# Extra filler matmuls in the tensor engine's prologue, around the scale and energy products

A Trainium2 kernel in raw Bass, reviewed for correctness before it was run.

## The reference

~~~python
import numpy as np
import jax
import jax.numpy as jnp
def _softmax(x, axis=-1):
    return jax.nn.softmax(x, axis=axis)
def _gelu(x):
    return jax.nn.gelu(x, approximate=True)
def _silu(x):
    return jax.nn.silu(x)
def _sigmoid(x):
    return jax.nn.sigmoid(x)
def _layernorm(x, axis=-1, eps=1e-05):
    m = jnp.mean(x, axis=axis, keepdims=True)
    v = jnp.var(x, axis=axis, keepdims=True)
    return (x - m) / jnp.sqrt(v + eps)
def _scatter_add(tgt, idx, src, axis=0):
    return tgt.at[idx].add(src)
def _segment_sum(src, seg, n):
    return jax.ops.segment_sum(src, seg, n)
kernel_name = 'mk_cond_resid_d1_seqx_r4_586c96'
def setup_inputs(seed: int=0):
    np.random.seed(seed)
    _w = jnp.asarray
    def _rec_inputs():
        import jax
        import jax.numpy as jnp
        _rk = jax.random.key(seed)
        x = -0.0003929 + 0.9999 * jax.random.normal(jax.random.fold_in(_rk, 1), (128, 64, 1024), jnp.float32)
        _lenS = 64 - jax.random.randint(jax.random.fold_in(_rk, 7), (128,), 0, max(1, 64 // 4) + 1, jnp.int32)
        _lenS2 = 64 - jax.random.randint(jax.random.fold_in(_rk, 8), (128,), 0, max(1, 64 // 4) + 1, jnp.int32)
        cond_512 = 0.00782532 + 1.00527 * jax.random.normal(jax.random.fold_in(_rk, 11), (128, 128), jnp.float32)
        return (x, cond_512)
    x, cond_512 = _rec_inputs()
    def _L0_cond_setup():
        import jax, jax.numpy as jnp
        from jax import lax
        import numpy as np
        CIN, COUT, K, STYLE_DIM = (64, 64, 3, 128)
        N_LAYERS = 4
        TYPES = ('same', 'upsample', 'same', 'downsample')
        SCALE = 1.0 / float(np.sqrt(CIN * K ** 2))
        EPS = 1e-08
        _BK = np.array([1.0, 3.0, 3.0, 1.0], dtype=np.float32)
        BLUR_K = _BK / _BK.sum()
        def _blur(x, kern, pad):
            B, C, _ = x.shape
            xp = jnp.pad(x, ((0, 0), (0, 0), (pad[0], pad[1])))
            w = jnp.broadcast_to(kern.astype(x.dtype)[None, None, :], (C, 1, kern.shape[0]))
            return lax.conv_general_dilated(xp, w, (1,), 'VALID', feature_group_count=C, dimension_numbers=('NCH', 'OIH', 'NCH'))
        def _conv_same(x, w):
            p = (K - 1) // 2
            return lax.conv_general_dilated(x[None], w, (1,), [(p, p)], dimension_numbers=('NCH', 'OIH', 'NCH'))[0]
        def _conv_down(x, w):
            return lax.conv_general_dilated(x[None], w, (2,), 'VALID', dimension_numbers=('NCH', 'OIH', 'NCH'))[0]
        def _conv_up(x, w_t):
            return lax.conv_transpose(x[None], w_t, (2,), 'VALID', dimension_numbers=('NCH', 'IOH', 'NCH'), transpose_kernel=True)[0]
        def _layer(x, style, w, b, mw, mb, typ):
            s = style @ mw.T + mb
            weight = SCALE * w * s[:, None, :, None]
            demod = lax.rsqrt(jnp.sum(weight * weight, axis=(2, 3)) + EPS)
            weight = weight * demod[:, :, None, None]
            blur_k = jnp.asarray(BLUR_K)
            if typ == 'same':
                out = jax.vmap(_conv_same)(x, weight) + b[None, :, None]
            elif typ == 'upsample':
                out = jax.vmap(_conv_up)(x, weight.transpose(0, 2, 1, 3)) + b[None, :, None]
                out = _blur(out, 2.0 * blur_k, (1, 1))
            elif typ == 'downsample':
                xb = _blur(x, blur_k, (2, 2))
                out = jax.vmap(_conv_down)(xb, weight) + b[None, :, None]
            else:
                raise NotImplementedError(typ)
            return out
        key = jax.random.key(seed)
        ks = jax.random.split(key, 6)
        B, L = (16, 1024)
        return {'x': jax.random.normal(ks[0], (B, CIN, L), dtype=jnp.float32), 'style': jax.random.normal(ks[1], (B, STYLE_DIM), dtype=jnp.float32), 'weights': jax.random.normal(ks[2], (N_LAYERS, COUT, CIN, K), dtype=jnp.float32), 'biases': jax.random.normal(ks[3], (N_LAYERS, COUT), dtype=jnp.float32) * 0.1, 'mod_w': jax.random.normal(ks[4], (N_LAYERS, CIN, STYLE_DIM), dtype=jnp.float32) / np.sqrt(STYLE_DIM), 'mod_b': 1.0 + 0.1 * jax.random.normal(ks[5], (N_LAYERS, CIN), dtype=jnp.float32)}
    _L0_cond_all = _L0_cond_setup()
    _L0_cond_in = {k: v for k, v in _L0_cond_all.items() if k in ('weights', 'biases', 'mod_w', 'mod_b')}
    del _L0_cond_all
    return {'x': x, 'cond_512': cond_512, 'L0_cond_weights': _L0_cond_in['weights'], 'L0_cond_biases': _L0_cond_in['biases'], 'L0_cond_mod_w': _L0_cond_in['mod_w'], 'L0_cond_mod_b': _L0_cond_in['mod_b']}
def reference(x, cond_512, L0_cond_weights, L0_cond_biases, L0_cond_mod_w, L0_cond_mod_b):
    import jax
    import jax.numpy as jnp
    def _L0_cond_ref(x, style, weights, biases, mod_w, mod_b):
        import jax, jax.numpy as jnp
        from jax import lax
        import numpy as np
        CIN, COUT, K, STYLE_DIM = (64, 64, 3, 128)
        N_LAYERS = 4
        TYPES = ('same', 'upsample', 'same', 'downsample')
        SCALE = 1.0 / float(np.sqrt(CIN * K ** 2))
        EPS = 1e-08
        _BK = np.array([1.0, 3.0, 3.0, 1.0], dtype=np.float32)
        BLUR_K = _BK / _BK.sum()
        def _blur(x, kern, pad):
            B, C, _ = x.shape
            xp = jnp.pad(x, ((0, 0), (0, 0), (pad[0], pad[1])))
            w = jnp.broadcast_to(kern.astype(x.dtype)[None, None, :], (C, 1, kern.shape[0]))
            return lax.conv_general_dilated(xp, w, (1,), 'VALID', feature_group_count=C, dimension_numbers=('NCH', 'OIH', 'NCH'))
        def _conv_same(x, w):
            p = (K - 1) // 2
            return lax.conv_general_dilated(x[None], w, (1,), [(p, p)], dimension_numbers=('NCH', 'OIH', 'NCH'))[0]
        def _conv_down(x, w):
            return lax.conv_general_dilated(x[None], w, (2,), 'VALID', dimension_numbers=('NCH', 'OIH', 'NCH'))[0]
        def _conv_up(x, w_t):
            return lax.conv_transpose(x[None], w_t, (2,), 'VALID', dimension_numbers=('NCH', 'IOH', 'NCH'), transpose_kernel=True)[0]
        def _layer(x, style, w, b, mw, mb, typ):
            s = style @ mw.T + mb
            weight = SCALE * w * s[:, None, :, None]
            demod = lax.rsqrt(jnp.sum(weight * weight, axis=(2, 3)) + EPS)
            weight = weight * demod[:, :, None, None]
            blur_k = jnp.asarray(BLUR_K)
            if typ == 'same':
                out = jax.vmap(_conv_same)(x, weight) + b[None, :, None]
            elif typ == 'upsample':
                out = jax.vmap(_conv_up)(x, weight.transpose(0, 2, 1, 3)) + b[None, :, None]
                out = _blur(out, 2.0 * blur_k, (1, 1))
            elif typ == 'downsample':
                xb = _blur(x, blur_k, (2, 2))
                out = jax.vmap(_conv_down)(xb, weight) + b[None, :, None]
            else:
                raise NotImplementedError(typ)
            return out
        out = x
        for i, typ in enumerate(TYPES):
            out = _layer(out, style, weights[i], biases[i], mod_w[i], mod_b[i], typ)
        return out
    x = x + _L0_cond_ref(x, cond_512, L0_cond_weights, L0_cond_biases, L0_cond_mod_w, L0_cond_mod_b)
    return x
_drawn_inputs = setup_inputs
def setup_inputs(seed=0):
    import zlib
    import numpy as np
    out = dict(_drawn_inputs(seed))
    spreads = {}
    factors = {}
    for name, (base, spread) in spreads.items():
        noise = np.random.default_rng([zlib.crc32(name.encode()), seed]).standard_normal(out[name].shape)
        drawn = base * np.exp(spread * noise) if base else spread * noise
        out[name] = jnp.asarray(drawn.astype(out[name].dtype))
    for name, factor in factors.items():
        out[name] = (out[name] * factor).astype(out[name].dtype)
    return out
~~~

## The kernel before

This version passed the check below.

Parts that the change does not touch are left out, as marked.

~~~python
from contextlib import ExitStack
import concourse.bass as bass
from concourse import mybir
ALU = mybir.AluOpType
ACT = mybir.ActivationFunctionType
F32 = mybir.dt.float32
F32R = mybir.dt.float32r
B = 128
C = 64
NG = 4
NGR = B // NG
NC = NG * C
Q = 2
NQ = B // Q
H = 256
XW = H + 2
EC = 32
XR = 3
XH = 3
TR = 2
YR = 2
NP = 4
NX = 9
LAST = B - 2 * NG
JUNK = 10
EPS = 1e-8 * (C * 9)
PROLOGUE = [(0, 0), (0, 1), (0, 2), (0, 3), (0, 4), (0, 5), (0, 6), (1, 0), (1, 1)]
FIRST = [[(1, 2), (1, 3)], [(1, 4), (1, 5), (1, 6)], [(2, 0), (2, 1)], [(2, 2), (2, 3), (3, 0), (3, 1)]]
SLOTS = [[(1, 4), (1, 5), (1, 6)], [(2, 2)], [(2, 3)], [(3, 0), (3, 1)]]
S0, W0, W1, S2, W2, W3, W4 = range(7)
PARTS = [slice(S0, W1 + 1), slice(S2, W3 + 1)]
# ... lines 32 to 35 left out
ORDER = PROLOGUE + [x for b in range(B) for x in units_of(b)]
PLACE = {x: n for n, x in enumerate(ORDER)}
def build(nc, xin, xe, cw, a2, b1, q3, ed, wt2, wt, m2, m301, eye, out, oute):
    with ExitStack() as ctx:
        def sb(name, shape, dt=F32):
            return ctx.enter_context(nc.sbuf_tensor(name, shape, dt))
        def sem(name):
            return ctx.enter_context(nc.semaphore(name))
        X = sb("X", [128, XR, Q, 4, XW])
        xh = sb("xh", [128, XH, Q, 3, XW], F32R)
        xl = sb("xl", [128, XH, Q, 3, XW], F32R)
        T = sb("T", [128, TR, Q, 2, H])
        Wf = sb("Wf", [128, 7, NG, C])
        W = sb("W", [128, 2, 7, 2, NG, 2, C], F32R)
        M = sb("M", [128, 2, NG, C], F32R)
# ... lines 51 to 57 left out
        ID = sb("ID", [128, NG, C])
        A2h = sb("A2h", [128, 512], F32R)
        A2l = sb("A2l", [128, 512], F32R)
        B1h = sb("B1h", [128, 6, 2, C], F32R)
# ... lines 62 to 67 left out
        E = sb("E", [128, 4, 3, 128])
        MS = sb("MS", [128, 2 * 128 + 8])
        EYE = sb("EYE", [128, 128])
        S = sb("S", [128, 4, B])
        DD = sb("DD", [128, 4, B])
        RR = sb("RR", [128, 4, B])
# ... lines 74 to 83 left out
        XE = sb("XE", [128, B, 8])
        EP = sb("EP", [128, B, 3])
        ZE = sb("ZE", [128, EC, 7])
        Y = sb("Y", [128, EC, 12])
        U = sb("U", [128, EC, 10])
        HH = sb("HH", [128, EC, 10])
# ... lines 90 to 94 left out
        WT = Tw[0:64, 0:768].rearrange("p (l t m) -> p l t m", l=4, t=3)
        A2f = Tw[:, 768:1280]
        Cf = Tw[:, 1280:1792].rearrange("p (d m) -> p d m", d=4)
        SQ = X[0:64, XR - 1].rearrange("p q e k -> p (q e k)")[:, 0:1536].rearrange("p (l t m) -> p l t m", l=4, t=3)
        M301 = flat3(Wf, 0, 384)
        eyes = [EYE[:]] + [flat3(Wf, a, a + 128) for a in (384, 512, 640)]
        ST = MS[:, 128:256]
        BB = MS[:, 256:264].rearrange("p (k l) -> p k l", k=2)
        b1w = flat(b1s, 0, 4 * C).rearrange("p (s c) -> p s c", s=4)
        B1hw, B1lw = (t[:].rearrange("p a v b -> p (a v b)") for t in (B1h, B1l))
        XS = flat(b1s, 0, 8 * EC).rearrange("p (b n) -> p b n", n=8)
        XB = flat(b1s, 8 * EC, 15 * EC).rearrange("p (b n) -> p b n", n=7)
        Y2 = flat(RR, 0, 10 * EC).rearrange("p (b n) -> p b n", n=10)
        def psum(name):
            return ctx.enter_context(nc.psum_tensor(name, [128, 512], F32))
        pg = [psum(f"pg{i}") for i in range(NP)]
        pe_ = psum("pe")
        py = [psum(f"py{i}") for i in range(YR)]
        ps = psum("ps")
        shared = lambda b: (pg[PLACE[NGR - 1, 3] % NP] if b > LAST and b % 2 else pg[PLACE[1, 3] % NP] if b == 1 else ps)[:, 0:H]
        RP = pe_[:, 128:512].rearrange("p (l b) -> p l b", l=3)
# ... lines 116 to 138 left out
        AT = {2: 0, 0: 1, 1: 2, 3: 3}
        L = {0: 0, 1: 1, 3: 2, 2: 3}
# ... lines 141 to 231 left out
            load(2)
            sp.dma_start(XE[:], xe).then_inc(s_in["xe"], 16)
            sp.wait_ge(s_h0, 1)
            sp.wait_ge(s_l0, 1)
            sp.dma_start(r32(W[hi, 0, S0, :, pair(0), 1]), r32(W[lo, 0, S0, :, pair(0), 0])).then_inc(s_w0, 16)
            sp.dma_start(r32(W[hi, 0, W0:W1 + 1, :, pair(0), 1]), r32(W[lo, 0, W0:W1 + 1, :, pair(0), 0])).then_inc(s_w1, 16)
            sp.dma_start(r32(W[lo, 0, W1, :, pair(0), 1]), r32(W[hi, 0, W0, :, pair(0), 0])).then_inc(s_w1, 16)
            cross(0, 0)
            cross(0, 1)
            for g in range(NGR):
                n = NG // Q * g
                if n + XR < NQ:
                    load(n + XR)
                last = g + 2 == NGR
                if last:
                    last_cross(0)
                late = g + 3 == NGR
                if late:
                    cross(g + 1, 0)
                if n:
                    store(n - 1)
                if last:
                    last_cross(1)
                elif g + 1 < NGR:
                    for k in range(1 if late else 0, 3 if g else 2):
                        cross(g + 1, k)
                if n + 1 + XR < NQ:
                    load(n + 1 + XR)
                store(n)
            sp.wait_ge(s_ed, 5 * (B // EC))
            sp.dma_start(oute, EP[:]).then_inc(s_eo, 16)
            n = NQ - 1
            for k, (q, e) in enumerate(((0, slice(0, 2)), (1, 1), (1, 0))):
                sp.wait_ge(s_y, Q * n + k + 1)
                sp.dma_start(out[n * Q + q][:, e], T[:, n % TR, q, e]).then_inc(s_st[n % TR], 16)
            for i in range(TR):
                sp.wait_ge(s_st[i], 16 * (len(range(i, NQ, TR)) + (2 if i == n % TR else 0)))
            sp.wait_ge(s_eo, 16)
        @block.tensor
        def _(pe):
            def taps(b, o, e, js, onto=False, k=0):
                g, i = divmod(b, NG)
                n, q = divmod(b, Q)
                for k, (j, start, stop) in enumerate(js, k):
                    w = [W[:, g % 2, j, t, at(i)].rearrange("p r m -> p (r m)") for t in range(2)]
                    m = split_mm(pe, o, w[0], w[1], xh[:, n % XH, q, e, k:k + H], xl[:, n % XH, q, e, k:k + H], start, stop, onto)
                return m
            def conv_shared(b):
                g, i = divmod(b, NG)
                n, q = divmod(b, Q)
                if g == NGR - 1 and q == 0:
                    pe.wait_ge(s_hl, 2 * (i // Q) + 2)
                    pe.wait_ge(s_ll, 2 * (i // Q) + 2)
                    pe.wait_ge(s_wz[i // Q], 16 * 6)
                    pe.wait_ge(s_vh, 4)
                    pe.wait_ge(s_vl, 4)
                elif i == 0 or b == Q:
                    pe.wait_ge(s_wh, 3 * g + 2)
                    pe.wait_ge(s_wl, 3 * g + 2)
                    pe.wait_ge(s_w[g % 2], crossed(g))
                    if b == Q:
                        pe.wait_ge(s_vh, 3)
                        pe.wait_ge(s_wl, 3)
                if q == 0:
                    pe.wait_ge(s_xh, n + 1)
                    pe.wait_ge(s_xl, n + 1)
                pe.wait_ge(s_ae, b - 1 if b > LAST or b == 2 else b)
                taps(b, shared(b), XO, ((S0, True, False), (S2, False, False), (W4, False, True))).then_inc(s_a, 1)
            def first_shared():
                o = [shared(b) for b in range(Q)]
                pe.wait_ge(s_h0, 1)
                pe.wait_ge(s_l0, 1)
                pe.wait_ge(s_w0, 16 * 2)
                pe.wait_ge(s_xh, 1)
                pe.wait_ge(s_xl, 1)
                taps(0, o[0], XO, ((S0, True, False),))
                pe.wait_ge(s_ce, PLACE[0, 6] + 1)
                taps(1, o[1], XO, ((S0, True, False),))
                pe.wait_ge(s_h0, 2)
                pe.wait_ge(s_l0, 2)
                pe.wait_ge(s_vh, 1)
                pe.wait_ge(s_vl, 1)
                taps(0, o[0], XO, ((S2, False, False),), k=1)
                pe.wait_ge(s_vh, 2)
                pe.wait_ge(s_vl, 2)
                taps(0, o[0], XO, ((W4, False, True),), k=2).then_inc(s_a, 1)
                taps(1, o[1], XO, ((S2, False, False), (W4, False, True)), k=1).then_inc(s_a, 1)
            def conv_rest(b):
                pe.wait_ge(s_ae, b + 1)
                if b == 0:
                    pe.wait_ge(s_w1, 16 * 2)
                    pe.wait_ge(s_vl, 3)
                o = [py[b % YR][:, 0:H], py[b % YR][:, H:2 * H]]
                if b == B - 1:
                    o[0] = ps[:, 0:H]
                m = taps(b, o[1], XO1, ((W1, False, False), (W3, False, True)), True)
                if b == B - 1:
                    m.then_inc(s_p, 1)
                    pe.wait_ge(s_ae, b + 2)
                taps(b, o[0], XE0, ((W0, False, False), (W2, False, False), (W4, False, True)), True).then_inc(s_p, 1)
            def unit(g, u):
                n = PLACE[g, u]
                o = [bank(pg[n % NP], 2)[:, v] for v in range(2)]
                both = pg[n % NP][:, :]
                if (g, u) == (1, 3):
                    pe.wait_ge(s_ae, 2)
                if n >= NP:
                    h, v = ORDER[n - NP]
                    if v < 2:
                        pe.wait_ge(s_q2l, 2 * h + v + 1)
                    elif v < 4:
                        pe.wait_ge(s_gl, 3 * h + 2 * v - 3)
                    else:
                        pe.wait_ge(s_ce, n - NP + 1)
                def a_(p, d):
                    return [t[:, 256 * p + 128 * d:256 * p + 128 * d + 128] for t in (A2h, A2l)]
                def b_(o, v, p, first, last):
                    if p < 2:
                        w = [t[:, 2 * v - p + 1].rearrange("p r i -> p (r i)") for t in (B1h, B1l)]
                        return split_mm(pe, o, *w, Q2h[:, p], Q2l[:, p], first, last)
                    w = [t[:, (0, 4 * C, 7 * C)[v - 1]:(2 * C, 6 * C, 9 * C)[v - 1]] for t in (B1dh, B1dl)]
                    return lone_mm(pe, o, *w, Q2h[:, 2], first, last)
                def part(t, p):
                    return t[:, p].rearrange("p v n -> p (v n)") if isinstance(p, slice) else t[:, p]
                def c_(o, d, p, first, last, onto=False):
                    return split_mm(pe, o, Ch[:, d, :], Cl[:, d, :], part(Gh, p), part(Gl, p), first, last, onto)
                def lone_c(o, d, first, last, onto=False):
                    pe.matmul(o, Ch[:, 2 + d, :], Gh[:, 3], start=first, stop=False, skip_group_check=onto)
                    return pe.matmul(o, Cl[:, 2 + d, :], Gh[:, 3], start=False, stop=last, skip_group_check=onto)
                if u == 0:
                    pe.wait_ge(s_q3h, g + 1)
                    w, v, r, z = a_(0, 1), a_(1, 0), Q3h[:, 0], Q3h[:, 1]
                    if g == 0:
                        pe.wait_ge(s_a2, 1)
                    pe.wait_ge(s_q3l, 2 * g + 1)
                    split_mm(pe, o[0], *a_(0, 0), r, Q3l[:], True, True)
                    split_mm(pe, o[1], *w, r, Q3l[:], True, False)
                    pe.wait_ge(s_q3l, 2 * g + 2)
                    m = lone_mm(pe, o[1], *v, z, False, True)
                elif u == 1:
                    m = lone_mm(pe, o[0], *a_(1, 1), Q3h[:, 1], True, True)
                elif u == 2:
                    pe.wait_ge(s_q2h, 2 * g + 2)
                    pe.wait_ge(s_q2l, 2 * g + 2)
                    b_(o[0], 0, 0, True, False)
                    b_(o[0], 0, 1, False, True)
                    b_(o[1], 1, 0, True, False)
                    b_(o[1], 1, 1, False, False)
                    if g == 0:
                        pe.wait_ge(s_b1d, 16 * 4)
                    m = b_(o[1], 1, 2, False, True)
                elif u == 3:
                    b_(o[0], 2, 0, True, False)
                    b_(o[0], 2, 1, False, False)
                    b_(o[0], 2, 2, False, True)
                    m = b_(o[1], 3, 2, True, True)
                elif u == 4:
                    pe.wait_ge(s_gh, 2 * g + 1)
                    pe.wait_ge(s_gl, 3 * g + 1)
                    c_(both, 0, slice(0, 2), True, False, True)
                    m = c_(o[1], 1, 0, False, True, True)
                elif u == 5:
                    pe.wait_ge(s_gh, 2 * g + 2)
                    pe.wait_ge(s_gl, 3 * g + 3)
                    c_(both, 1, slice(1, 3), True, False, True)
                    c_(o[0], 0, 2, False, False, True)
                    m = lone_c(o[1], 0, False, True, True)
                else:
                    m = lone_c(o[0], 1, True, True)
                m.then_inc(s_c, 1)
            def edge(c, k):
                pe.wait_ge(s_ed, 5 * c + k + 1)
                o = lambda n: pe_[:, 0:n * EC].rearrange("p (b n) -> p b n", n=n)
                if k == 0:
                    for t in (1, 2):
                        pe.matmul(o(6), E[:, 0, t, :], XS[:, :, t:t + 6], start=t == 1, stop=False, skip_group_check=True)
                    m = pe.matmul(o(6)[:, :, 1:6], E[:, 0, 0, :], XS[:, :, 1:6], start=False, stop=True, skip_group_check=True)
                elif k == 1:
                    pe.matmul(o(6), E[:, 1, 0, :], ZE[:, :, 1:7], start=True, stop=False, skip_group_check=True)
                    pe.matmul(o(6)[:, :, 1:6], E[:, 1, 2, :], ZE[:, :, 1:6], start=False, stop=True, skip_group_check=True)
                    m = pe.matmul(pe_[:, 6 * EC:11 * EC], E[:, 1, 1, :], ZE[:, :, 1:6], start=True, stop=True)
                elif k == 2:
                    for t in (1, 2):
                        pe.matmul(o(8), E[:, 2, t, :], U[:, :, t:t + 8], start=t == 1, stop=False, skip_group_check=True)
                    m = pe.matmul(o(8)[:, :, 1:8], E[:, 2, 0, :], U[:, :, 1:8], start=False, stop=True, skip_group_check=True)
                else:
                    for t in range(3):
                        m = pe.matmul(pe_[:, 0:3 * EC], E[:, 3, t, :], XB[:, :, t:t + 5:2], start=t == 0, stop=t == 2)
                m.then_inc(s_e, 1)
            pe.wait_ge(s_j, 1)
            for _ in range(4):
                pe.matmul(py[1][:, :], A2h[:, 0:128], A2h[:, :], start=True, stop=True)
            def scale(l, w):
                return pe.matmul(scales[l], w, ST, start=True, stop=True)
            def energy(o, l):
                for t in range(3):
                    m = pe.matmul(o, SQ[:, AT[l], t], tmp[0:64, L[l], :], start=t == 0, stop=t == 2)
                return m
            pe.wait_ge(s_in["m2"], 16)
            scale(2, MS[:, 0:128]).then_inc(s_pp, 1)
            pe.matmul(py[1][:, :], A2h[:, 0:128], A2h[:, :], start=True, stop=True)
            pe.wait_ge(s_sq, 1)
            pe.wait_ge(s_ss, 1)
            energy(pe_[:, 0:128], 2).then_inc(s_pp, 1)
            pe.wait_ge(s_in["m301"], 16)
            scale(3, M301[:, 0:128]).then_inc(s_pp, 1)
            pe.wait_ge(s_in["b1"], 16)
            pe.wait_ge(s_in["eye"], 16)
            pe.wait_ge(s_ey, 1)
            for k, e in enumerate((0, 1, 2, 3, 2, 1, 0)):
                a = (k + 1) // 2 * C
                m = pe.matmul(py[0][:, a:a + 2 * C], eyes[e], b1w[:, k % 2:4:2, :], start=k == 0, stop=k == 6, skip_group_check=True)
            m.then_inc(s_pp, 1)
            scale(0, M301[:, 128:256])
            scale(1, M301[:, 256:384]).then_inc(s_pp, 1)
            for x in PROLOGUE[:2]:
                unit(*x)
            pe.wait_ge(s_sq, 2)
            pe.wait_ge(s_ss, 2)
            energy(py[1][:, 0:128], 0)
            energy(py[1][:, 128:256], 1).then_inc(s_pp, 1)
            pe.wait_ge(s_ss, 3)
            pe.wait_ge(s_b1, 1)
            energy(py[0][:, 0:128], 3).then_inc(s_pp, 1)
            pe.wait_ge(s_b1, 1)
            for x in PROLOGUE[2:4]:
                unit(*x)
            def constant(w, l):
                for t in range(3):
                    m = pe.matmul(pe_[0:64, 0:128], w(t), tmp[0:64, l, :], start=t == 0, stop=t == 2)
                m.then_inc(s_pp, 1)
            pe.wait_ge(s_in["ed"], 16)
            pe.wait_ge(s_k0, K_K1)
            constant(lambda t: E[0:64, 1, t, 0:64], 0)
            pe.wait_ge(s_cl, 1)
            for x in PROLOGUE[4:7]:
                unit(*x)
            pe.wait_ge(s_sc, SC_D)
            for i in range(JUNK):
                pe.matmul(py[i % YR][:, :], A2h[:, 0:128], A2h[:, :], start=True, stop=True)
            for x in PROLOGUE[7:]:
                unit(*x)
            first_shared()
            conv_rest(0)
            pe.wait_ge(s_sc, SC_K2)
            constant(lambda t: WT[:, AT[2], t], 3)
            for x in FIRST[0]:
                unit(*x)
            pe.wait_ge(s_sc, SC_K3)
            constant(lambda t: WT[:, AT[3], t], 2)
            conv_rest(1)
            for x in FIRST[1]:
                unit(*x)
            conv_shared(2)
            for x in FIRST[2]:
                unit(*x)
            conv_rest(2)
            conv_shared(3)
            edge(0, 0)
            for x in FIRST[3]:
                unit(*x)
            for b in range(NG, LAST):
                g, i = divmod(b, NG)
                for x in units_of(b):
                    unit(*x)
                late = units_of(b + 1)
                if not late:
                    conv_shared(b)
                conv_rest(b - 1)
                if late:
                    conv_shared(b)
                if i == 3 and g % 2 == 0:
                    edge(*divmod(g // 2, 4))
            for x in units_of(LAST):
                unit(*x)
            conv_rest(LAST - 1)
            conv_shared(LAST)
            for b in range(LAST + 1, B):
                conv_shared(b)
                conv_rest(b - 1)
                if b == B - 3:
                    edge(B // EC - 1, 3)
            conv_rest(B - 1)
        @block.scalar
        def _(act):
            act.dma_start(WT[:, 0], wt2.rearrange("p (t m) -> p t m", t=3)).then_inc(s_in["wt2"], 16)
            def x_high(n):
                act.wait_ge(s_x[n % XR], 16 * (n // XR + 1))
                act.wait_ge(s_s, n + 1)
                if n >= XH:
                    act.wait_ge(s_p, Q * (n - XH + 1))
                act.copy(xh[:, n % XH], X[:, n % XR, :, 1:4]).then_inc(s_xh, 1)
            def shared_copy(b):
                act.wait_ge(s_a, b + 1)
                if b >= YR:
                    act.wait_ge(s_y, b - YR + 1)
                act.copy(py[b % YR][:, :].rearrange("p (e k) -> p e k", e=2),
                         shared(b).unsqueeze(1).to_broadcast([128, 2, H])).then_inc(s_ae, 1)
            def result(b):
                n, q = divmod(b, Q)
                act.wait_ge(s_p, b + 1)
                if q == 0 and n >= TR:
                    act.wait_ge(s_st[n % TR], 16 * (n // TR))
                act.activation(T[:, n % TR, q].rearrange("p e k -> p (e k)"), py[b % YR][:, :], ACT.Identity,
                               bias=cv[:, col(b):col(b) + 1], scale=DD[:, L[3], col(b):col(b) + 1]).then_inc(s_y, 1)
            def q3_full(g):
                act.wait_ge(s_q3h, g)
                act.wait_ge(s_q3l, 2 * g)
                for i in range(NG):
                    m = act.mul(Q3f[:, :, of(i)], q3s[:], D32[:, g * NG + i:g * NG + i + 1])
                m.then_inc(s_q3f, 1)
            def q3_high(g):
                act.wait_ge(s_q3f, g + 1)
                if g:
                    act.wait_ge(s_c, cnt(g - 1, 1))
                act.copy(Q3h[:], Q3f[:]).then_inc(s_q3h, 1)
            def high(g, u):
                act.wait_ge(s_ce, cnt(g, u))
                k = 1 if u == 1 else 2
                src = bank(pg[PLACE[g, u] % NP], k)
                if u < 2:
                    if g:
                        act.wait_ge(s_c, cnt(g - 1, 3))
                    act.copy(Q2h[:, 2 * u:2 * u + k], src).then_inc(s_q2h, 1)
                else:
                    if g:
                        act.wait_ge(s_c, cnt(g - 1, 6))
                    act.copy(Gh[:, 2 * u - 4:2 * u - 2], src).then_inc(s_gh, 1)
            def w_high(g, k):
                if k < 2:
                    act.wait_ge(s_cd, 2 * g + k + 1)
                    if g >= 2:
                        act.wait_ge(s_p, NG * (g - 1))
                    act.copy(taps_of(g, 0, k), Wf[:, PARTS[k]]).then_inc(s_wh, 1)
                else:
                    act.wait_ge(s_ce, cnt(g, 6))
                    if g:
                        act.wait_ge(s_w[(g - 1) % 2], crossed(g - 1))
                    act.copy(M[:, 0], Wf[:, W4]).then_inc(s_wh, 1)
            def pair_high(a, k):
                s_ = (s_wh if a else s_h0)
                if k < 2:
                    act.wait_ge(s_cd, k + 1)
                    act.copy(W[:, 0, PARTS[k], 0, pair(a), 0], Wf[:, PARTS[k], pair(a)]).then_inc(s_, 1)
                else:
                    act.wait_ge(s_ce, cnt(0, 6))
                    act.copy(M[:, 0, pair(a)], Wf[:, W4, pair(a)]).then_inc(s_, 1)
            def last_high(a, k):
                act.wait_ge(s_cd, 2 * (NGR - 1) + k + 1)
                act.wait_ge(s_p, NG * (NGR - 2))
                act.copy(W[:, (NGR - 1) % 2, PARTS[k], 0, pair(a), 0], Wf[:, PARTS[k], pair(a)]).then_inc(s_hl, 1)
            def square(a, e):
                return act.activation(SQ[:, a:e].rearrange("p l t (d m) -> p (l t) d m", d=2),
                                      WT[:, a:e].rearrange("p l t m -> p (l t) m").unsqueeze(2).to_broadcast(
                                          [64, 3 * (e - a), 2, C]), ACT.Square).then_inc(s_sq, 1)
            def root(r, e):
                return act.activation(r, e, ACT.Abs_reciprocal_sqrt, bias=eps[:, 0:1]).then_inc(s_rr, 1)
            act.wait_ge(s_eps, 1)
            act.activation(RR[:, 0, 0:1], eps[:], ACT.Abs_reciprocal_sqrt)
            act.wait_ge(s_in["wt2"], 16)
            square(0, 1)
            act.wait_ge(s_in["m2"], 16)
            act.wait_ge(s_pp, PP_S2)
            act.activation(tmp[0:64, L[2]], scales[2][0:64], ACT.Square, bias=BB[0:64, 1, 2:3]).then_inc(s_ss, 1)
            act.wait_ge(s_pp, PP_E2)
            root(RR[:, L[2]], pe_[:, 0:128])
            act.wait_ge(s_in["wt"], 16)
            square(1, 4)
            act.wait_ge(s_in["a2"], 16)
            act.copy(A2h[:], A2f).then_inc(s_k0, 1)
            act.wait_ge(s_in["q3"], 16)
            act.wait_ge(s_sc, SC_D32)
            for i in range(NG):
                m = act.mul(Q3h[:, :, of(i)], q3s[:], D32[:, i:i + 1])
            m.then_inc(s_q3h, 1)
            act.wait_ge(s_pp, PP_B1)
            act.wait_ge(s_ms, 1)
            act.copy(B1hw[:, C:11 * C].rearrange("p (m h c) -> p m h c", m=5, h=2),
                     py[0][:, 0:5 * C].rearrange("p (m c) -> p m c", m=5).unsqueeze(2).to_broadcast([128, 5, 2, C])).then_inc(s_k0, 1)
            act.wait_ge(s_pp, PP_S01)
            for l in (2, 1):
                act.activation(S[:, l], scales[l], ACT.Identity, bias=BB[:, 1, l:l + 1]).then_inc(s_sa, 1)
            for l in (0, 1):
                m = act.activation(tmp[0:64, l], scales[l][0:64], ACT.Square, bias=BB[0:64, 1, l:l + 1])
            m.then_inc(s_ss, 1)
            act.activation(tmp[0:64, L[3]], S[0:64, 3], ACT.Square).then_inc(s_ss, 1)
            act.wait_ge(s_in["cw"], 16)
            act.copy(Ch[:], Cf).then_inc(s_k0, 1)
            high(0, 0)
            high(0, 1)
            act.wait_ge(s_pp, PP_E01)
            root(RR[:, 0:2], two(py[1][:, 0:256]))
            act.activation(S[:, 0], scales[0], ACT.Identity, bias=BB[:, 1, 0:1]).then_inc(s_sa, 1)
            act.wait_ge(s_pp, PP_E3)
            root(RR[:, 2], py[0][:, 0:128])
            x_high(0)
            act.wait_ge(s_k, 1)
            act.mul(tmp[:, 0], DD[:, L[1]], BB[:, 0, 0:1]).then_inc(s_k0, 1)
            high(0, 2)
            q3_high(1)
            high(0, 3)
            act.wait_ge(s_sc, SC_D)
            act.mul(b0z[:], b0z[:], BB[:, 0, 0:1]).then_inc(s_k0, 1)
            pair_high(0, 0)
            act.copy(W[lo, 0, W2, 0, pair(0), 1], Wf[hi, W1, pair(0)])
            act.wait_ge(s_h0, 1)
            act.wait_ge(s_l0, 1)
            act.dma_start(r32(W[lo, 0, S0, :, pair(0), 1]), r32(W[hi, 0, W0, :, pair(0), 0])).then_inc(s_w0, 16)
            pair_high(0, 1)
            pair_high(0, 2)
            act.copy(W[hi, 0, S2:W3 + 1, 0, pair(0), 1], Wf[lo, S2:W3 + 1, pair(0)])
            act.copy(W[lo, 0, S2, 0, pair(0), 1], Wf[hi, W4, pair(0)]).then_inc(s_vh, 1)
            act.copy(W[lo, 0, W3:W4 + 1, 0, pair(0), 1], Wf[hi, W2:W3 + 1, pair(0)])
            act.copy(W[lo, 0, W4, 0, pair(0), 0], Wf[lo, W4, pair(0)])
            act.copy(W[hi, 0, W4, 0, pair(0), 1], Wf[lo, W4, pair(0)]).then_inc(s_vh, 1)
            pair_high(1, 0)
# ... lines 648 to 733 left out
            act.wait_ge(s_y, b - YR + 1)
            act.copy(py[b % YR][:, H:2 * H], shared(b)).then_inc(s_ae, 1)
            act.copy(ps[:, 0:H], shared(b)).then_inc(s_ae, 1)
            result(B - 2)
            for k, (e, o) in enumerate(((1, py[b % YR][:, H:2 * H]), (0, ps[:, 0:H]))):
                act.wait_ge(s_p, b + 1 + k)
                act.activation(T[:, b // Q % TR, b % Q, e], o, ACT.Identity, bias=cv[:, col(b):col(b) + 1],
# ... lines 741 to 825 left out
        def _(dve):
# ... lines 827 to 962 left out
            def units_full(g):
# ... lines 964 to 970 left out
                w_low(g, 0)
            dve.memset(r32(A2h[:]), 0.0).then_inc(s_j, 1)
            for d in range(2):
                dve.memset(r32(W[hi, d, W4, :, :, 0]), 0.0)
# ... lines 975 to 986 left out
            dve.wait_ge(s_k0, K_A2)
            tt(A2l[:], A2f, r32(A2h[:]), ALU.subtract).then_inc(s_a2, 1)
            dve.wait_ge(s_q3f, 1)
            dve.wait_ge(s_q3h, 1)
# ... lines 991 to 994 left out
            tt(B1lw[:, C:11 * C].rearrange("p (m h c) -> p m h c", m=5, h=2),
               py[0][:, 0:5 * C].rearrange("p (m c) -> p m c", m=5).unsqueeze(2).to_broadcast([128, 5, 2, C]),
               r32(B1hw[:, C:11 * C]).rearrange("p (m h c) -> p m h c", m=5, h=2), ALU.subtract).then_inc(s_b1, 1)
            dve.wait_ge(s_sa, 2)
# ... lines 999 to 1005 left out
            for k in range(3):
                link(newton(k, slice(0, 2), two(py[1][:, 0:256]), RP[:, 0:2]))
            stt(out=D10c[:], in0=DD[:, L[0]], scalar=1.0 / 32.0, in1=DD[:, L[1]], op0=ALU.mult, op1=ALU.mult).then_inc(s_k, 1)
            dve.wait_ge(s_rr, 3)
            link(newton(0, 2, py[0][:, 0:128], ps[:, 256:384]))
            link(newton(1, 2, None, ps[:, 256:384]))
            dve.wait_ge(s_k, 1)
# ... lines 1013 to 1016 left out
            low(0, 3)
            stt(out=b0z[:], in0=py[1][:, 0:128], scalar=EPS, in1=DD[:, L[0]], op0=ALU.add, op1=ALU.mult)
            reached(stt(out=inv3[:], in0=py[0][:, 0:128], scalar=EPS, in1=DD[:, L[3]], op0=ALU.add, op1=ALU.mult))
            dve.wait_ge(s_sa, 3)
            full(0, 4)
# ... lines 1022 to 1121 left out
_MIX = [b // 4 * 4 + (0, 2, 1, 3)[b % 4] for b in range(B)]
def layouts(x, cond_512, w, bia, mw, mb):
    import numpy as np
    f = np.float32
    B, C, L = x.shape
# ... lines 1127 to 1164 left out
_ORDER = ["xin", "xe", "cw", "a2", "b1", "q3", "ed", "wt2", "wt", "m2", "m301", "eye"]
def kernel(x, cond_512, L0_cond_weights, L0_cond_biases, L0_cond_mod_w, L0_cond_mod_b):
# ... lines 1167 to 1173 left out
    args = [nc.dram_tensor(f"in_{n}", d[n].shape, F32, kind="ExternalInput").ap() for n in _ORDER]
    out = nc.dram_tensor("out_0", (B, 128, 2, H), F32, kind="ExternalOutput").ap()
    oute = nc.dram_tensor("out_1", (128, B, 3), F32, kind="ExternalOutput").ap()
# ... lines 1177 to 1184 left out
~~~

## The change

The tensor engine idles in the prologue while it waits for weight loads and for activations from the other engines, and its clock drops when it idles. The change puts more throwaway matmuls into those gaps: two instead of one after the layer 2 scale product, and three new ones after the layer 0 and 1 scale products. They multiply `A2h` by itself into `py[1]`, a bank whose contents are not needed yet, so no result should change and the first real units should run on a warm array.

~~~diff
--- before.py
+++ after.py
@@ -428,9 +428,10 @@
                     m = pe.matmul(o, SQ[:, AT[l], t], tmp[0:64, L[l], :], start=t == 0, stop=t == 2)
                 return m
             pe.wait_ge(s_in["m2"], 16)
             scale(2, MS[:, 0:128]).then_inc(s_pp, 1)
-            pe.matmul(py[1][:, :], A2h[:, 0:128], A2h[:, :], start=True, stop=True)
+            for _ in range(2):
+                pe.matmul(py[1][:, :], A2h[:, 0:128], A2h[:, :], start=True, stop=True)
             pe.wait_ge(s_sq, 1)
             pe.wait_ge(s_ss, 1)
             energy(pe_[:, 0:128], 2).then_inc(s_pp, 1)
             pe.wait_ge(s_in["m301"], 16)
@@ -443,8 +444,10 @@
                 m = pe.matmul(py[0][:, a:a + 2 * C], eyes[e], b1w[:, k % 2:4:2, :], start=k == 0, stop=k == 6, skip_group_check=True)
             m.then_inc(s_pp, 1)
             scale(0, M301[:, 128:256])
             scale(1, M301[:, 256:384]).then_inc(s_pp, 1)
+            for _ in range(3):
+                pe.matmul(py[1][:, :], A2h[:, 0:128], A2h[:, :], start=True, stop=True)
             for x in PROLOGUE[:2]:
                 unit(*x)
             pe.wait_ge(s_sq, 2)
             pe.wait_ge(s_ss, 2)
~~~

## The check

The check is the build for the chip, then a run in the instruction-level simulator with its race detector on. The run must end, and the outputs must be finite and agree with the reference within bounds. The ways it can end:

A. it passes
B. a data race: two accesses to the same memory (SBUF, PSUM or DRAM) that nothing orders, a PSUM bank conflict among them
C. a semaphore race: a wait that different increments can meet, or an increment or clear that is not ordered with a wait and can change what the wait sees
D. deadlock or hang: instructions wait on each other for ever, whether the build finds the cycle, the simulator stops, or the run times out
E. NaN or inf turns up in an output or on the way
F. wrong values: finite, but they differ from the reference by more than the check allows
G. a read of memory that was never written or still holds another tile's data, or an access out of bounds
H. the build refuses the kernel: no space, an operand or instruction that the hardware rules do not allow, or a check of the builder such as low-precision accumulation
I. the chip stops the program with an error

## The review, before the run

The change adds four matmuls and no semaphore operation. All semaphore counts and waits therefore stay as they were. What remains is what the new matmuls read (`A2h`) and write (`py[1]`), and where they stand.

**`A2h`, writers.** There are two. DVE zeroes it with `dve.memset(r32(A2h[:]), 0.0).then_inc(s_j, 1)`. ACT later fills it with `act.copy(A2h[:], A2f).then_inc(s_k0, 1)`.

**First site, one matmul becomes two.** PE has passed `pe.wait_ge(s_j, 1)`, so the memset is done. PE then issues `energy(pe_[:, 0:128], 2).then_inc(s_pp, 1)`. ACT waits `act.wait_ge(s_pp, PP_E2)` before `root(RR[:, L[2]], ...)`, and only later copies `A2h`. Matmuls complete in program order, so the second filler has finished reading before that increment. Safe.

**Second site, three new matmuls.** They follow `scale(1, M301[:, 256:384]).then_inc(s_pp, 1)` and precede `unit(0, 0)`. At this point ACT is released from `PP_E2` and is working through:
- `root`
- `act.wait_ge(s_in["wt"], 16)` and `square(1, 4)`
- `act.wait_ge(s_in["a2"], 16)`
- the copy into `A2h`

Write before read would need PE to have waited on something that follows the copy. Since `PP_E2`, PE has waited on `s_in["m301"]`, `s_in["b1"]`, `s_in["eye"]` and `s_ey`. The first three are input loads.

`s_ey` announces the scaled identities. Its increment is in omitted code, but no ACT instruction between the start of its block and the copy raises it. DVE first looks at the copy at `dve.wait_ge(s_k0, K_A2)`, then makes `A2l` and raises `s_a2`. The identities have no reason to come after that.

Read before write would need ACT to wait, before the copy, on an increment that follows the fillers. ACT's last PE wait before the copy is `PP_E2`, which is too early. `PP_B1` and `PP_S01` come after the copy in ACT's stream, and both are raised before the fillers anyway.

The existing users of `A2h` show what is missing. `unit(0, 0)` waits `s_q3h`, which ACT raises after the copy, and `s_a2`. The `JUNK` loop stands behind `unit(0, 0)`. The new fillers stand in front of those waits. PE may read zeros, new values or a mixture. The product is discarded, so no output would differ, but the accesses are unordered and a race detector reports exactly that.

**`py[1]`.** Its next use is `energy(py[1][:, 0:128], 0)`, on PE with `start=True`, so the fillers' values are overwritten in order. DVE and ACT read those energies only after `PP_E01`. The definition of `scales` is omitted. `scales[2]` cannot be in `py[1]`, because the earlier filler would have destroyed it. If `scales[0]` or `scales[1]` were there, the new fillers would overwrite them while ACT reads after `PP_S01`, which would again be an unordered access. The Trainium skill's page on PSUM says two engines in one bank and quadrant collide even at different addresses.

**`py[0]`, `pe_`, `pg`.** The new code does not touch them.

**Build rules.** Each filler repeats the operands and the 512-column fp32 output of fillers that already build. `A2h` was written through `r32(A2h[:])` or by ACT in its own dtype. Safe.

**Uninitialised reads.** `A2h` was fully zeroed before `s_j`, so no NaN bytes are read.

**Deadlock.** No waits were added, and the fillers need no event to finish. Safe.

**Least trust:** the three fillers before `PROLOGUE[:2]`, reading `A2h` against ACT's copy. The only thing that could rescue them is a hidden increment of `s_ey` placed after `K_A2`.

A 9%, B 86%, C 1%, D 1%, E 0.5%, F 1.5%, G 0.5%, H 0.5%, I 0%.

Forecast: B.

## The result

The version failed with a data race.

~~~text
RaceCondition: Single-core race (core 0)
READ(A2h) without proper synchronization with prior op WRITE(A2h) which is Activation instruction #7, but this READ is only synchronized with Activation instructions through #4.
Prior Instruction I-6645 : ACT TensorCopy wait:S[i_a2]>=16 out=[dt.float32r@A2h_set:[[512, 128], [1, 512]]] in=[dt.float32@T_set+768:[[2048, 128], [1, 512]]]  update:S[k0]++1
Current Instruction I-841 :  PE Matmult out=[dt.float32@py1_set:[[512, 128], [1, 512]]] in=[dt.float32r@A2h_set:[[512, 128], [1, 512]], dt.float32r@A2h_set:[[512, 128], [1, 128]]] start_tensor_calc=True stop_tensor_calc=True tile_size=(128, 128) tile_position=(0, 0) 
~~~

## The repair

A later version passed the same check. Against the failing version:

~~~diff
--- before.py
+++ after.py
@@ -439,19 +439,20 @@
             pe.wait_ge(s_in["b1"], 16)
             pe.wait_ge(s_in["eye"], 16)
             pe.wait_ge(s_ey, 1)
             for k, e in enumerate((0, 1, 2, 3, 2, 1, 0)):
                 a = (k + 1) // 2 * C
                 m = pe.matmul(py[0][:, a:a + 2 * C], eyes[e], b1w[:, k % 2:4:2, :], start=k == 0, stop=k == 6, skip_group_check=True)
             m.then_inc(s_pp, 1)
             scale(0, M301[:, 128:256])
             scale(1, M301[:, 256:384]).then_inc(s_pp, 1)
-            for _ in range(3):
+            pe.wait_ge(s_k0, K_A2)
+            for _ in range(2):
                 pe.matmul(py[1][:, :], A2h[:, 0:128], A2h[:, :], start=True, stop=True)
             for x in PROLOGUE[:2]:
                 unit(*x)
             pe.wait_ge(s_sq, 2)
             pe.wait_ge(s_ss, 2)
             energy(py[1][:, 0:128], 0)
             energy(py[1][:, 128:256], 1).then_inc(s_pp, 1)
             pe.wait_ge(s_ss, 3)
             pe.wait_ge(s_b1, 1)
~~~

## Why

**The fault.** The three fillers added after `scale(1, M301[:, 256:384]).then_inc(s_pp, 1)` read `A2h`. Nothing orders those reads against ACT's `act.copy(A2h[:], A2f).then_inc(s_k0, 1)`.

`A2h` is written twice in the lines shown. DVE first zeroes it with `dve.memset(r32(A2h[:]), 0.0).then_inc(s_j, 1)`, so that fillers have something finite to multiply. ACT later puts the real operand there. A filler is therefore ordered only if it finishes before ACT can start the copy, or starts after the copy has signalled.

**The tool's numbers.** Counting ACT's stream from one, with waits attached to the instruction behind them:
1. `act.dma_start(WT[:, 0], ...)`
2. the activation into `RR[:, 0, 0:1]`
3. `square(0, 1)`
4. the `Square` into `tmp[0:64, L[2]]`, which raises `s_ss`
5. `root(RR[:, L[2]], pe_[:, 0:128])`
6. `square(1, 4)`
7. the copy into `A2h`

This agrees with the message: the write is "Activation instruction #7", and the read is synchronized "through #4". PE's last wait on ACT is `pe.wait_ge(s_ss, 1)`, which is number 4. The waits after it, on `s_in["m301"]`, `s_in["b1"]`, `s_in["eye"]` and `s_ey`, add nothing from ACT. The numbering scheme itself is inferred from this agreement.

**Which site.** The printed matmul reads `A2h` twice and writes all of `py1`. The opening loop of four and the first site's fillers stand before `pe.wait_ge(s_ss, 1)`, so they could not be synchronized through number 4. The `JUNK` loop stands behind `unit(0, 0)`, which waits on `s_q3h` and `s_a2`, both raised after the copy. That leaves the second site. Which of the three fillers was reported cannot be read from the message.

**The other direction.** ACT does not wait for these fillers either. Its last wait on PE before the copy is `act.wait_ge(s_pp, PP_E2)`, which the layer 2 energy raises earlier in PE's stream. The first-site fillers are older than that increment, so they are ordered before the copy.

**The repair.** The line that removes the race is `pe.wait_ge(s_k0, K_A2)`. It is the wait that DVE already uses before it reads the copied `A2h`. The copy's own completion raises `s_k0`, and it is the first `s_k0` increment among the ACT lines shown. The fillers now start after the write, and no later write of `A2h` is shown. That is a real ordering, so it cures the fault and does not merely quiet the checker.

Nothing shown lets the wait block for ever, and the repaired version ran to its end. In front of the copy ACT waits on input loads, on `s_eps`, whose increment is in omitted code, and on PE increments up to `PP_E2`, which PE has already raised.

The change from `range(3)` to `range(2)` has no part in the cure. Two fillers without the wait would read the same bytes in the same unordered place (not run). The doubled filler at the first site stayed in the passing version, so it was harmless.

**Not settled.** The definitions of `K_A2` and `scales` are left out. The passing version still fills `py[1]` directly after the layer 0 and 1 scales, so the fillers' bank raises no objection there. Whether ACT or PE usually comes first on a chip is not shown.

## On a chip

By the code, the outputs would not suffer: the fillers' products go to `py[1]`, and `energy(py[1][:, 0:128], 0)` and the energy after it start with `start=True`, so zeros, new values or a mixture in `A2h` would be discarded. The Trainium skill's overview page calls unsynchronised access to the same memory a real hazard in general, but nothing shown says that an SBUF read beside a write raises an error. A chip run of this version is not run.

## The review in hindsight

The review forecast B and named the right place. The step that decided it was checking both directions for the second site: which ACT progress PE had waited for, and which PE progress ACT had waited for before the copy. Neither closed. Comparing with the older users of `A2h` confirmed it: `unit(0, 0)` waits on `s_q3h` and `s_a2`, and the `JUNK` loop stands behind it.

It also separated the two sites correctly. The passing repair keeps the doubled filler at the first site and adds a wait only at the second.

One point could have been sharper. The review listed PE's waits since the layer 2 energy but did not state the last ACT instruction that PE had actually waited for. `pe.wait_ge(s_ss, 1)` fixes that at the `Square` into `tmp[0:64, L[2]]`, three instructions before the copy, which is what the tool printed. The doubts over `s_ey` and `scales` rested on omitted lines and were marked as such.

## What to carry to other kernels

A throwaway instruction still reads its operands, so a filler needs the same ordering as real work even when its result is discarded. When a filler is copied to a new place in the stream, list every write of its source buffer and ask for each one whether the filler is ordered before or after it there. A buffer that is first zeroed for warm-up and later filled with real data has a stretch between the two in which each read needs its own proof. If the filler must come after the write, wait on the semaphore that the writing instruction itself raises, and check that the count waited for cannot be reached without that increment.
